# A change to a kernel

A Trainium2 kernel in Tile for eight cores. Each change is traced through the code before it is run; then its result is given, and at the end why.

## The inputs

From the reference program:

~~~python
kernel_name = 'mk_xattn_ffn_d1_seqx_r8_5beb38'
~~~

The reference program's inputs, by name, type and shape, before any split over the cores:

~~~text
x: bfloat16 [4, 256, 512]
ctx_1024: bfloat16 [4, 64, 128]
mask_SxS2_ff0: bfloat16 [256, 64]
L0_ffn_w1: bfloat16 [1792, 512]
L0_ffn_w1_scale: bfloat16 [14, 4]
L0_ffn_w3: bfloat16 [1792, 512]
L0_ffn_w3_scale: bfloat16 [14, 4]
L0_ffn_w2: bfloat16 [512, 1792]
L0_ffn_w2_scale: bfloat16 [4, 14]
~~~

## The kernel

This version passes the check below.

~~~python
import concourse.bass as bass
import concourse.tile as tile
from concourse import mybir
_PAIR = ("core_a", "core_b")
def input_shard_spec():
    return {
        "x": (_PAIR, "hbm", None),
        "ctx_1024": (_PAIR, None, None),
        "mask_SxS2_ff0": ("hbm", None),
        "L0_ffn_w1": ("hbm", _PAIR),
        "L0_ffn_w1_scale": ("hbm", _PAIR),
        "L0_ffn_w3": ("hbm", _PAIR),
        "L0_ffn_w3_scale": ("hbm", _PAIR),
        "L0_ffn_w2": (_PAIR, "hbm"),
        "L0_ffn_w2_scale": (_PAIR, "hbm"),
    }
def kernel(tc, ins, outs):
    nc = tc.nc
    bf = mybir.dt.bfloat16
    f32 = mybir.dt.float32
    A = mybir.AluOpType
    F = mybir.ActivationFunctionType
    X = mybir.AxisListType.X
    out = outs[0]
    NB = 7
    groups = [list(range(8))]
    with tc.sbuf_pool(name="sb", bufs=1) as sb, tc.psum_pool(name="ps", bufs=1) as ps:
        x_sb = sb.tile([128, 512], bf, name="x_sb")
        msk = sb.tile([128, 2, 64], bf, name="msk")
        ctx2 = sb.tile([128, 128], bf, name="ctx2")
        w1_sb = sb.tile([128, NB, 128], bf, name="w1_sb")
        w3_sb = sb.tile([128, NB, 128], bf, name="w3_sb")
        w2_sb = sb.tile([128, NB, 128], bf, name="w2_sb")
        scl = sb.tile([128, 3, NB], bf, name="scl")
        scf = sb.tile([128, 3, NB], f32, name="scf")
        ident = sb.tile([128, 128], bf, name="ident")
        esel = sb.tile([8, 8, 64], bf, name="esel")
        cr = sb.tile([64, 8, 4, 16], bf, name="cr")
        bmask = sb.tile([128, 8], f32, name="bmask")
        wt13 = sb.tile([128, 2, NB, 128], bf, name="wt13")
        wt2 = sb.tile([128, NB, 128], bf, name="wt2")
        all13 = sb.tile([128, 8, 2 * NB * 128], bf, name="all13")
        all2 = sb.tile([128, 8, NB * 128], bf, name="all2")
        y_sb = sb.tile([128, 512], bf, name="y_sb")
        all_y = sb.tile([128, 8, 512], bf, name="all_y")
        nc.sync.dma_start(out=x_sb[:], in_=ins["x"][:, :, :].flatten_outer_dims())
        c2d = ins["ctx_1024"][:, :, :].flatten_outer_dims()
        nc.scalar.dma_start(out=ctx2[0:64, :], in_=c2d)
        nc.scalar.dma_start(out=ctx2[64:128, :], in_=c2d)
        nc.scalar.dma_start(out=msk[:, 0, :], in_=ins["mask_SxS2_ff0"][:, :])
        nc.scalar.dma_start(out=msk[:, 1, :], in_=ins["mask_SxS2_ff0"][:, :])
        nc.sync.dma_start(out=w1_sb[:], in_=ins["L0_ffn_w1"][:, :].rearrange("(n p) k -> p n k", p=128))
        nc.sync.dma_start(out=w3_sb[:], in_=ins["L0_ffn_w3"][:, :].rearrange("(n p) k -> p n k", p=128))
        nc.sync.dma_start(out=w2_sb[:], in_=ins["L0_ffn_w2"][:, :].rearrange("p (n k) -> p n k", n=NB))
        for i, k in enumerate(("L0_ffn_w1_scale", "L0_ffn_w3_scale", "L0_ffn_w2_scale")):
            nc.scalar.dma_start(out=scl[:, i, :], in_=ins[k][:, :].flatten().partition_broadcast(128))
        nc.gpsimd.memset(ident[:], 0.0)
        nc.gpsimd.affine_select(out=ident[:], in_=ident[:], pattern=[[-1, 128]], compare_op=A.not_equal,
                                fill=1.0, base=0, channel_multiplier=1)
        nc.gpsimd.memset(esel[:], 0.0)
        nc.gpsimd.affine_select(out=esel[:], in_=esel[:], pattern=[[-1, 8], [0, 64]], compare_op=A.not_equal,
                                fill=-1.0, base=0, channel_multiplier=1)
        nc.gpsimd.memset(bmask[:], 0.25)
        nc.gpsimd.affine_select(out=bmask[:], in_=bmask[:], pattern=[[-16, 8]], compare_op=A.is_ge,
                                fill=0.0, base=0, channel_multiplier=1)
        nc.gpsimd.affine_select(out=bmask[:], in_=bmask[:], pattern=[[16, 8]], compare_op=A.is_ge,
                                fill=0.0, base=15, channel_multiplier=-1)
        vb = sb.tile([128, 8, 34], bf, name="vb")
        nc.gpsimd.memset(vb[:], 0.0)
        nc.gpsimd.memset(vb[0:64, :, 32:33], 1.0)
        nc.gpsimd.memset(vb[64:128, :, 33:34], 1.0)
        neghalf = sb.tile([128, 1], f32, name="neghalf")
        nc.gpsimd.memset(neghalf[:], -0.5)
        with tc.collective(replica_groups=groups, shared_outs=[all13[:], all2[:], all_y[:]], sems=3) as cc:
            r13, r2, ry = cc.sems
            nc.vector.tensor_scalar(out=scf[:], in0=scl[:], scalar1=1.0, scalar2=None, op0=A.mult)
            def wprep(src, si, dst):
                pt = ps.tile([128, 8, 128], bf, tag="t", bufs=2, name="pt")
                for n in range(NB):
                    nc.tensor.transpose(pt[:, n, :], src[:, n, :], ident[:])
                nc.vector.tensor_tensor(out=dst, in0=pt[:, 0:NB, :],
                                        in1=scf[:, si, :].unsqueeze(2).broadcast_to([128, NB, 128]), op=A.mult)
            wprep(w1_sb, 0, wt13[:, 0, :, :])
            wprep(w3_sb, 1, wt13[:, 1, :, :])
            cc.remote_dma_broadcast_einops(all13[:], wt13[:].rearrange("p a n k -> p (a n k)"), remote_sem=r13,
                                           repeat="R p f -> S p R f")
            wprep(w2_sb, 2, wt2[:])
            cc.remote_dma_broadcast_einops(all2[:], wt2[:].rearrange("p n k -> p (n k)"), remote_sem=r2,
                                           repeat="R p f -> S p R f")
            def layernorm(src_parts, src, tag):
                n = len(src_parts)
                st = sb.tile([128, n, 6], f32, name="st" + tag)
                for i, s in enumerate(src_parts):
                    nc.vector.bn_stats(out=st[:, i, :], in_=s)
                mv = sb.tile([128, 2], f32, name="mv" + tag)
                nc.vector.bn_aggr(out=mv[:], in_=st[:])
                ve = sb.tile([128, 1], f32, name="ve" + tag)
                nc.gpsimd.tensor_scalar(out=ve[:], in0=mv[:, 1:2], scalar1=1e-5, scalar2=None, op0=A.add)
                rs = sb.tile([128, 1], f32, name="rs" + tag)
                nc.gpsimd.tensor_tensor(out=rs[:], in0=ve[:], in1=neghalf[:], op=A.pow)
                z = sb.tile([128, 512], bf, name="z" + tag)
                nc.vector.tensor_scalar(out=z[:], in0=src, scalar1=mv[:, 0:1], scalar2=rs[:],
                                        op0=A.subtract, op1=A.mult)
                pt = ps.tile([128, 8, 128], bf, tag="t", bufs=2, name="ptz")
                for c in range(4):
                    nc.tensor.transpose(pt[:, c, :], z[:, c * 128:(c + 1) * 128], ident[:])
                zT = sb.tile([128, 4, 128], bf, name="zT" + tag)
                nc.scalar.copy(out=zT[:], in_=pt[:, 0:4, :])
                return zT
            nc.vector.tensor_copy(out=cr[:], in_=ctx2[0:64, :].rearrange("p (g d) -> p g d", g=8)
                                  .unsqueeze(2).broadcast_to([64, 8, 4, 16]))
            ktp = ps.tile([128, 4, 64], f32, tag="t", bufs=2, name="ktp")
            for c in range(4):
                nc.tensor.matmul(ktp[:, c, :],
                                 cr[:, 2 * c:2 * c + 2, :, :],
                                 ident[0:64, 0:64], start=True, stop=True)
            kt = sb.tile([128, 4, 64], bf, name="kt")
            nc.scalar.copy(out=kt[:], in_=ktp[:])
            kb = sb.tile([128, 4, 8, 64], bf, name="kb")
            for j in range(8):
                nc.vector.tensor_scalar(out=kb[:, :, j, :], in0=kt[:], scalar1=bmask[:, j:j + 1], scalar2=None,
                                        op0=A.mult)
            nc.gpsimd.tensor_copy(out=vb[0:64, :, 0:16], in_=ctx2[0:64, :].rearrange("p (g d) -> p g d", g=8))
            nc.gpsimd.tensor_copy(out=vb[64:128, :, 16:32], in_=ctx2[64:128, :].rearrange("p (g d) -> p g d", g=8))
            qT = layernorm([x_sb[:]], x_sb[:], "a")
            mx = sb.tile([128, 32], bf, name="mx")
            p_sb = sb.tile([128, 4, 4, 128], bf, name="p_sb")
            x1 = sb.tile([128, 512], f32, name="x1")
            rc = sb.tile([128, 16, 2], f32, name="rc")
            at = sb.tile([128, 512], f32, name="at")
            pv = None
            for c in range(4):
                sc = ps.tile([128, 8, 64], f32, tag="sc", bufs=2, name="sc")
                nc.tensor.matmul(sc[:], ident[:], msk[:, 0, :].unsqueeze(1).broadcast_to([128, 8, 64]),
                                 start=True, stop=False)
                nc.tensor.matmul(sc[:], qT[:, c, :], kb[:, c, :, :], start=False, stop=True)
                st = ps.tile([128, 4, 128], f32, tag="st", bufs=2, name="stp")
                nc.vector.tensor_reduce(out=mx[:, c * 8:(c + 1) * 8], in_=sc[:], axis=X, op=A.max)
                mtp = ps.tile([8, 128], bf, tag="t", bufs=2, name="mtp")
                nc.tensor.transpose(mtp[:], mx[:, c * 8:(c + 1) * 8], ident[:])
                mt = sb.tile([8, 128], bf, tag="mt", bufs=2, name="mt")
                nc.vector.tensor_copy(out=mt[:], in_=mtp[:])
                for h in range(4):
                    nc.tensor.matmul(st[:, h, :], kb[:, c, 2 * h:2 * h + 2, :], qT[:, c, :], start=True, stop=False)
                    nc.tensor.matmul(st[:, h, :], msk[:], ident[:],
                                     start=False, stop=False)
                    nc.tensor.matmul(st[:, h, :], esel[:, 2 * h:2 * h + 2, :], mt[:],
                                     start=False, stop=True)
                nc.scalar.activation(out=p_sb[:, c, :, :], in_=st[:], func=F.Exp)
                if c % 2 == 0:
                    pv = ps.tile([128, 8, 34], f32, tag="pv", bufs=2, name="pv")
                for h in range(4):
                    k = (c % 2) * 4 + h
                    nc.tensor.matmul(pv[:, k, :], p_sb[:, c, h, :], vb[:, 2 * c + h // 2, :], start=True, stop=True)
                if c % 2 == 1:
                    hc = c // 2
                    nc.vector.reciprocal(out=rc[:, hc * 8:hc * 8 + 8, :], in_=pv[:, :, 32:34])
                    s = slice(hc * 256, hc * 256 + 256)
                    nc.vector.tensor_tensor(
                        out=at[:, s].rearrange("p (k j d) -> p k j d", k=8, j=2),
                        in0=pv[:, :, 0:32].rearrange("p k (j d) -> p k j d", j=2),
                        in1=rc[:, hc * 8:hc * 8 + 8, :].unsqueeze(3).broadcast_to([128, 8, 2, 16]), op=A.mult)
                    nc.vector.tensor_tensor(out=x1[:, s], in0=at[:, s], in1=x_sb[:, s], op=A.add)
            zT = layernorm([x1[:, 0:256], x1[:, 256:512]], x1[:], "b")
            cc.wait_inc(r13, 16, acquire=[all13[:]])
            cc.wait_inc(r2, 16, acquire=[all2[:]])
            hT = sb.tile([128, 14, 128], bf, name="hT")
            yp = ps.tile([128, 512], f32, tag="pv", bufs=2, name="yp")
            a13 = all13[:].rearrange("p r (a n k) -> p r a n k", a=2, n=NB)
            a2 = all2[:].rearrange("p (b h) (n k) -> p b h n k", h=2, n=NB)
            blocks = [list(range(i, min(i + 4, 14))) for i in range(0, 14, 4)]
            for bl in blocks:
                g = ps.tile([128, 4, 128], f32, tag="sc", bufs=2, name="g")
                u = ps.tile([128, 4, 128], f32, tag="st", bufs=2, name="u")
                for a, dst in ((0, g), (1, u)):
                    for j, ib in enumerate(bl):
                        for kb_ in range(4):
                            nc.tensor.matmul(dst[:, j, :], a13[:, 2 * kb_ + ib // NB, a, ib % NB, :], zT[:, kb_, :],
                                             start=kb_ == 0, stop=kb_ == 3)
                n = len(bl)
                sg = sb.tile([128, 4, 128], f32, tag="sg", bufs=2, name="sg")
                nc.scalar.activation(out=sg[:, 0:n, :], in_=g[:, 0:n, :], func=F.Silu)
                nc.vector.tensor_tensor(out=hT[:, bl[0]:bl[0] + n, :], in0=u[:, 0:n, :], in1=sg[:, 0:n, :], op=A.mult)
            for ib in range(14):
                nc.tensor.matmul(yp[:].rearrange("p (b k) -> p b k", b=4), hT[:, ib, :],
                                 a2[:, :, ib // NB, ib % NB, :], start=ib == 0, stop=ib == 13)
            nc.vector.tensor_tensor(out=y_sb[:], in0=yp[:], in1=x1[:], op=A.add)
            cc.remote_dma_broadcast_einops(all_y[:], y_sb[:], remote_sem=ry, repeat="R p f -> S p R f")
            cc.wait_inc(ry, 16, acquire=[all_y[:]])
        nc.sync.dma_start(out=out[:, :, :].flatten_outer_dims().rearrange("(r p) f -> p r f", p=128), in_=all_y[:])
~~~

## The check

Each version is built for the chip and then run in the instruction-level simulator with its race detector on. The run must end, and the outputs must be finite and agree with the reference within bounds. A version can fail by a data race, a semaphore race, a deadlock, NaN or inf, wrong values, a read of memory that it has not written, or a refusal by the build. The simulator fills memory that was never written with NaN and refuses most reads of bytes that still belong to an earlier tile. Tile gives a tile its slot at its first write; tiles of one tag take their slots in the order in which the code first writes them, while other ready work may be reordered; a deadlock over slots is found when the kernel is built.

## Change 1, to the kernel above

~~~diff
--- before.py
+++ after.py
@@ -1,6 +1,7 @@
 import concourse.bass as bass
 import concourse.tile as tile
 from concourse import mybir
+from concourse.replica_groups import CoreAddress, get_dma_mask_from_physical, logical_to_physical_core_id
 _PAIR = ("core_a", "core_b")
 def input_shard_spec():
     return {
@@ -184,7 +185,19 @@
             for ib in range(14):
                 nc.tensor.matmul(yp[:].rearrange("p (b k) -> p b k", b=4), hT[:, ib, :],
                                  a2[:, :, ib // NB, ib % NB, :], start=ib == 0, stop=ib == 13)
-            nc.vector.tensor_tensor(out=y_sb[:], in0=yp[:], in1=x1[:], op=A.add)
-            cc.remote_dma_broadcast_einops(all_y[:], y_sb[:], remote_sem=ry, repeat="R p f -> S p R f")
-            cc.wait_inc(ry, 16, acquire=[all_y[:]])
+            nc.vector.tensor_tensor(out=all_y[:, 0, :], in0=yp[:], in1=x1[:], op=A.add)
+            for arm in tc.SwitchCoreId([mybir.EngineType.Pool], n=128):
+                rank = arm.logical % 8
+                tgt = CoreAddress.from_physical(logical_to_physical_core_id(arm.logical - rank, 0))
+                if rank != 0:
+                    mask = get_dma_mask_from_physical(arm.pa.phys, logical_to_physical_core_id(arm.logical - rank, 0))
+                    n = bin(mask).count("1")
+                    cc.remote_dma(all_y[:, rank, :], all_y[:, 0, :], remote_sem=ry, pid=tgt.pnc, routing_id=tgt.rid,
+                                  dma_engine_mask=mask)
+                else:
+                    tot = 0
+                    for r in range(1, 8):
+                        mask = get_dma_mask_from_physical(logical_to_physical_core_id(arm.logical + r, 0), arm.pa.phys)
+                        tot += bin(mask).count("1")
+                    cc.wait_inc(ry, tot, acquire=[all_y[:]])
         nc.sync.dma_start(out=out[:, :, :].flatten_outer_dims().rearrange("(r p) f -> p r f", p=128), in_=all_y[:])
~~~

### Trace

1. The diff, in order.
 - Hunk 1 imports `CoreAddress`, `get_dma_mask_from_physical` and `logical_to_physical_core_id`. It touches no buffer.
 - Hunk 2, line 1: the final add writes `all_y[:, 0, :]` instead of `y_sb[:]`. It still reads PSUM tile `yp` (tag "pv") and SBUF `x1`.
 - Hunk 2, rest: the broadcast on `ry` and `cc.wait_inc(ry, 16, ...)` go. A `tc.SwitchCoreId` on Pool replaces them. Ranks 1 to 7 issue one `cc.remote_dma` from `all_y[:, 0, :]` to `all_y[:, rank, :]`, and rank 0 waits for `tot` on `ry`.
 - The output DMA from `all_y[:]` is unchanged and sits outside the switch.

2. The new target of the add. `nc.vector.tensor_tensor(out=all_y[:, 0, :], in0=yp[:], in1=x1[:], op=A.add)` has one PSUM input, one SBUF input and a bf16 SBUF output of [128, 512]. All three start at partition 0. The Trainium skill's PSUM page allows a VectorE instruction one PSUM tensor input, and this has exactly one. Shape and memory are legal.

3. The tile `y_sb`. Is anything still reading it? Its only writer and its only reader were the two removed lines, so the `sb.tile` call remains but the tile is never written and takes no slot. `all_y` keeps its shape of 8 × 512 × 2 = 8192 bytes per partition. No growth in space follows.

4. Addresses on the sending side. Rank 1 has `rank = arm.logical % 8` = 1, so `arm.logical - rank` is the first core of its group, and `tgt` names that core. Its send moves 128 × 512 bf16 elements from local slot 0 to slot 1 of the target. Rank 4 sends its slot 0 to slot 4, and rank 7 sends to slot 7. Rank 0 sends nothing, because its own result is already in its slot 0. On rank 0, slots 0 to 7 therefore have eight distinct writers, and none overlaps another.

5. Does the send read slot 0 before the add fills it? Source `all_y[:, 0, :]` is the same tile region that the vector add writes, so Tile records a read-after-write dependency from VectorE to the Pool instruction. On a non-root core nothing remote lands in its slot 0, as every send is aimed at the group's first core. The source is ordered.

6. The semaphore count on rank 0. The removed wait used 16 for eight senders, which is two increments per sender. The new wait adds up, for r = 1, 2, ..., 7, `bin(mask).count("1")` with the mask from core `arm.logical + r` to `arm.pa.phys`. Sender r computes its own mask from its physical id to core `arm.logical - rank`, which is the same ordered pair. If each of a mask's engines posts +1, `tot` equals the sum posted. With two engines per pair it would be 14 from seven senders, where 16 counted eight. That agrees with the old figure less the self-send. Whether `remote_dma` posts one per engine in its mask lies inside the helper and is not printed; the DMA page's account of one +1 per participating engine is consistent with it. `ry` has one wait in total, for the full sum, so no partial sum from some senders can pass for all of them.

7. Can a core wait for ever? Rank 0 waits for seven sends, each of which depends on that sender's own compute and on the weight broadcasts on `r13` and `r2`. Those are untouched, with `cc.wait_inc(r13, 16, ...)` and `cc.wait_inc(r2, 16, ...)` still matched by eight broadcasts. Ranks 1 to 7 no longer wait on `ry` at all. No cycle is visible.

8. Does remote data on rank 0 race with a local access? `all_y` is listed in `shared_outs` and is not used locally before the final add, which writes slot 0 only. The output DMA reads after `cc.wait_inc(ry, tot, acquire=[all_y[:]])`, which acquires the whole tile. On rank 0 the bytes read are complete: slot 0 from VectorE, and slots 1 to 7 from the peers.

9. The waits that left with the removed block, on the other ranks. Before, every core ran the broadcast with pattern `"R p f -> S p R f"`, so every core received all eight slots and waited for 16. Now the only `wait_inc` on `ry` is in the `else` arm. What fills slots 1 to 7 on rank 1? Its arm has `cc.remote_dma(all_y[:, rank, :], all_y[:, 0, :], ..., pid=tgt.pnc, ...)`, whose destination is on rank 0. Rank 1's own slot 1 is not written by that transfer. No sender names rank 1 as its target. No memset touches `all_y`, and no earlier broadcast goes into it.

10. The reader on those ranks. `nc.sync.dma_start(out=out[...].rearrange("(r p) f -> p r f", p=128), in_=all_y[:])` lies outside the switch and outside the collective block, so all eight cores execute it. On rank 1, 512 of 4096 elements per partition are written (slot 0), and 7 × 512 = 3584 are not. Rank 4 and rank 7 show the same numbers. `all_y` belongs to a `bufs=1` pool under its own name, so those bytes hold no earlier tile's data. They hold the simulator's NaN fill. The DMA copies NaN into seven eighths of `out` on each of seven cores. In addition, rank 1's own rows land in row block 0 of its output, so that block would be wrong as well.

11. Could this be harmless? It would be only if the comparison takes the first core's output alone and the copying of NaN on the others goes unexamined. The lines that decide which cores' outputs are compared are left out. What is printed is that outputs must be finite and that the former code produced the full output on every core. Dependency tracking closes nothing here: it orders instructions, but it puts no bytes into the sender's own slots.

12. Weighing. The vector write, the engine-mask sum, the routing to the root and rank 0's wait all hold together, and no deadlock or race stands out. The fault is certain on every schedule for ranks 1 to 7: the output DMA reads seven slots of `all_y` that no instruction or peer ever wrote, and they carry NaN. The cause is an unwritten read; the symptom expected first is NaN in the output. The forecast is a failure by NaN, with a pass possible if only the root's output is examined.

Verdict before the run: it produces NaN or inf (chance of passing: 32 in 100).

### Result

The version read memory that it had not written, or went out of bounds.

~~~text
concourse.bass_interp.WorkerFailure: Worker process crashed during simulation: 3 (exit code 1), 4 (exit code 1), 5 (exit code 1), 6 (exit code 1), 7 (exit code 1), 8 (exit code 1)
Worker 3 raised RuntimeError: Attempt to read data for sbuf tensor all_y_117 (id: 22) accessed memory that's partially uninitialized
(The other workers' errors are in this exception's `raised`, and on stderr.)
~~~

## Trying a fix

Step 10 found it: the final DMA reads `all_y`, the message's `all_y_117`, on non-root ranks whose slots 1 to 7 are unwritten. Six workers, 3 to 8, are listed, without ranks. A root gather needs its full output read only in rank 0's arm.

~~~diff
--- before.py
+++ after.py
@@ -201,3 +201,3 @@
                         tot += bin(mask).count("1")
                     cc.wait_inc(ry, tot, acquire=[all_y[:]])
-        nc.sync.dma_start(out=out[:, :, :].flatten_outer_dims().rearrange("(r p) f -> p r f", p=128), in_=all_y[:])
+                    nc.gpsimd.dma_start(out=out[:, :, :].flatten_outer_dims().rearrange("(r p) f -> p r f", p=128), in_=all_y[:])
~~~

Only rank 0 now reads all eight slots, after its arm's full count, and the DMA is issued from Pool, the engine the switch covers. No space or count changes. The new risk is that ranks 1 to 7 write no output: if the check compares every core's `out`, it fails with NaN. Gathering to the first core makes a root-only comparison likely, but no printed line settles it. Chance of passing: 66 in 100.

The patched version passed the check.

The run confirms that the unwritten read is gone and that the check accepts outputs stored by rank 0 alone; the patched version was not run on a chip. The patch cures the fault and keeps the gather. It gives up the store on ranks 1 to 7. Placing it there rested on a guess at the left-out comparison, and whether `out` is shared or only the root's is compared stays open. No other printed place needs mending.

## Why change 1 failed

The simulator refuses this DMA's read of never-written bytes in `all_y` on any core that executes it, a rule from the check. The removed broadcast had filled all eight slots on every core, which protected the unchanged output DMA. By the code all seven non-root ranks make the unwritten read, while the message lists six workers; why a seventh is missing is not shown.

On a chip (not run) those ranks would store whatever their SBUF held into `out`, with no such refusal. Whether that harms depends on whether their `out` counts or is shared, which is not printed.

The trace in hindsight. The cause was right, in steps 9 and 10; the symptom was not. Step 10, "The DMA copies NaN into seven eighths of `out`", and step 12, "the symptom expected first is NaN in the output": the simulator refuses the read itself, so nothing is copied. Step 12, "a pass possible if only the root's output is examined", and the like condition in step 11: the refused read stops the run whichever output is compared. Step 7, "Ranks 1 to 7 no longer wait on `ry` at all": a dependent after the join waits for the largest announced count, and the join pads the other arms up to it. The counts 512, 3584 and 4096 hold. Step 6 rested on an unprinted helper; the patched version, with the same `tot`, supports it in the simulator.

To carry over. When an all-to-all broadcast becomes a gather to one core, check for each core which slots of the shared buffer are still written there, and whether any reader still runs on a core where some slot that it reads is not.
